# A change to a kernel

A Trainium2 kernel in raw Bass. Each change is traced through the code before it is run; then its result is given, and at the end why.

## The inputs

The reference program's inputs, by name, type and shape:

~~~text
L0_attn_hidden_states: float32 [16, 256, 256]
L0_attn_Wr: float32 [2048, 256]
L0_attn_Wk: float32 [2048, 256]
L0_attn_Wv: float32 [2048, 256]
L0_attn_Wo: float32 [256, 2048]
L0_attn_time_decay: float32 [16, 128]
L0_attn_time_first: float32 [16, 128]
L0_attn_time_mix_k: float32 [1, 1, 256]
L0_attn_time_mix_v: float32 [1, 1, 256]
L0_attn_time_mix_r: float32 [1, 1, 256]
L0_ffn_wq_gate: int32 [704, 256]
L0_ffn_s_gate: float32 [704]
L0_ffn_wq_up: int32 [704, 256]
L0_ffn_s_up: float32 [704]
L0_ffn_wq_down: int32 [256, 704]
L0_ffn_s_down: float32 [256]
L1_attn_w_qa: float32 [192, 256]
L1_attn_q_a_ln_w: float32 [192]
L1_attn_w_qb: float32 [3072, 192]
L1_attn_w_kva: float32 [128, 256]
L1_attn_kv_a_ln_w: float32 [64]
L1_attn_w_kvb: float32 [4096, 64]
L1_attn_w_o: float32 [256, 2048]
L1_ffn_router_w: float32 [32, 256]
L1_ffn_e_bias: float32 [32]
L1_ffn_W_gate: float32 [32, 256, 128]
L1_ffn_W_up: float32 [32, 256, 128]
L1_ffn_W_down: float32 [32, 128, 256]
L1_ffn_shared_gate: float32 [256, 256]
L1_ffn_shared_up: float32 [256, 256]
L1_ffn_shared_down: float32 [256, 256]
~~~

## The kernel

This version passes the check below. Parts that the changes do not touch are left out, as marked.

~~~python
import numpy as np
import concourse.bass as bass
from concourse import mybir
from contextlib import ExitStack
F32 = mybir.dt.float32
F32R = mybir.dt.float32r
BF16 = mybir.dt.bfloat16
U32 = mybir.dt.uint32
I32 = mybir.dt.int32
ALU = mybir.AluOpType
ACT = mybir.ActivationFunctionType
AX = mybir.AxisListType
P = 128
D = 256
KD = D // P
SEQ = 256
TOKENS = 16 * SEQ
# ... lines 18 to 46 left out
    def sem(self, name):
        self.sems.append(self.nc.alloc_semaphore(name=f"{self.phase}_{name}"))
        return self.sems[-1]
# ... lines 50 to 53 left out
def rwkv_phase(nc, x_t, x_tok, w_rkvo, decay, first_u, mixes, x1):
    with ExitStack() as ctx:
# ... lines 56 to 115 left out
        def _(sp):
# ... lines 117 to 119 left out
            def load_x(blk):
                for k in range(KD):
                    sp.dma_start(x_now(k), x_t[k * P:(k + 1) * P, bass.ds(blk * BLK, BLK)]
                                 .rearrange("p (s t) -> p s t", s=BS)).then_inc(x_in_done, 16)
# ... lines 124 to 129 left out
            load_x(0)
            for c in range(4):
                load_w(c)
            def body(blk, first, last):
# ... lines 134 to 136 left out
                if not last:
                    sp.wait_ge(shift_scaled, 3 * blk + 3)
                    sp.wait_ge(mixed_done, 3 * blk + 3)
                    load_x(blk + 1)
# ... lines 141 to 231 left out
        def _(dve):
            dve.wait_ge(consts_in, 48)
            nc.vector.tensor_scalar(mix_rest[:, :], mix[:, :], -1.0, 1.0, ALU.mult, ALU.add)\
# ... lines 235 to 237 left out
            def mix_now(blk, q):
                dve.wait_ge(shift_scaled, 3 * blk + q + 1)
                for k in range(KD):
                    m = mixed[:, q, k, :].rearrange("p (s t) -> p s t", s=BS)
                    last = nc.vector.scalar_tensor_tensor(m, x_now(k), mix[:, q * KD + k:q * KD + k + 1],
                                                          m, ALU.mult, ALU.add)
# ... lines 244 to 259 left out
            def layer_norm(blk):
                dve.wait_ge(step_out_done, CH * (blk + 1))
                dve.wait_ge(res_in, 16 * (blk + 1))
                for h in range(2):
                    last = nc.vector.tensor_tensor(x_res[:, 2 * h:2 * h + 2, :],
                                                   out_ps[h][:, :].rearrange("p (j d) -> p j d", d=D),
                                                   x_res[:, 2 * h:2 * h + 2, :], ALU.add)
# ... lines 267 to 276 left out
                nc.vector.tensor_scalar(var_eps[:, :], moments[:, :, 1], LN_EPS, None, ALU.add)\
# ... lines 278 to 290 left out
            def body(blk, first, last):
                for c in range(CH):
# ... lines 293 to 304 left out
                    for q in range(BS):
                        last_scan = nc.vector.tensor_tensor_scan(
# ... lines 307 to 309 left out
                            op0=ALU.mult, op1=ALU.add)
                    last_scan.then_inc(scan_done, 1)
                    dve.wait_ge(scan_done, n + 1)
                    nc.vector.scalar_tensor_tensor(key[:, c % 2, :].rearrange("p (s t) -> p s t", s=BS),
                                                   kv[:, :].rearrange("p (s t) -> p s t", s=BS),
                                                   bonus_u[:, c:c + 1], state[:, :, 0:SEQ],
                                                   ALU.mult, ALU.add).then_inc(wkv_done, 1)
# ... lines 317 to 352 left out
                n = CH * blk + c
                pe.wait_ge(o_high_done, n + 1)
                pe.wait_ge(o_low_done, n + 1)
                if c == 0 and not (isinstance(blk, int) and blk == 0):
                    pe.wait_ge(res_added, blk)
                for j in range(BT):
                    for i, (op, wp) in enumerate(PARTS):
                        last = nc.tensor.matmul(out_ps[j // 2][:, (j % 2) * D:(j % 2 + 1) * D],
                                                o_part[op][:, c % 2, j * P:(j + 1) * P],
                                                w_part[wp][:, c, 3 * D:4 * D],
                                                start=(c == 0 and i == 0 and j % 2 == 0),
                                                stop=(c == CH - 1 and i == 2),
                                                skip_group_check=True)
                last.then_inc(step_out_done, 1)
            def body(blk, first, last):
                for c in range(CH):
                    project(blk, c, first)
                    if c >= 2:
                        step_out(blk, c - 2)
                    elif not first:
                        step_out(blk - 1, CH - 2 + c)
            over_blocks(pe, body)
            step_out(NB - 1, CH - 2)
            step_out(NB - 1, CH - 1)
HID = 704
HC = -(-HID // P)
HPAD = HC * P
HTAIL = HID - (HC - 1) * P
ZERO_POINT = 128.0
E = 32
CAP = -(-5 * TOKENS // (4 * E))
CH2 = CAP // 2
# ... lines 385 to 391 stand in the diff
        s = Scope(nc, ctx, "ffn")
        ident = s.sb("ident", [P, P])
        empty = s.sb("empty", [P, ROW])
        code = s.sb("code", [P, 2, KD, HID], I32)
        code_down = s.sb("code_down", [P, HC, D], I32)
        centred = s.sb("centred", [P, 2, KD, HID])
        centred_down = s.sb("centred_down", [P, HC, D])
        w_part = [s.sb("w_high", [P, 2, KD, HPAD], F32R), s.sb("w_low", [P, 2, KD, HPAD], F32R)]
        wd_part = [s.sb("wd_high", [P, HC, D], F32R), s.sb("wd_low", [P, HC, D], F32R)]
        scale_hid = s.sb("scale_hid", [P, 2, HC])
        scale_out = s.sb("scale_out", [P, 2, D])
        x_rows = s.sb("x_rows", [P, BT, D])
        x_res = s.sb("x_res", [P, BT, D])
        xt_part = [s.sb("xt_high", [P, 2, KD, BLK], F32R), s.sb("xt_low", [P, 2, KD, BLK], F32R)]
        gate = s.sb("gate", [P, 2, BLK])
        hidden = s.sb("hidden", [P, 2, BLK])
        h_part = [s.sb("h_high", [P, 2, BLK], F32R), s.sb("h_low", [P, 2, BLK], F32R)]
        y_rows = s.sb("y_rows", [P, BT, D])
        x_out = s.sb("x_out", [P, BT, D])
        stats = s.sb("stats", [P, BT, 6])
        moments = s.sb("moments", [P, BT, 2])
        minus_half = s.sb("minus_half", [P, BT])
        var_eps = s.sb("var_eps", [P, BT])
        rstd = s.sb("rstd", [P, BT])
        hid_ps = [[s.ps(f"{q}{i}") for q in ("gate", "up")] for i in range(2)]
        out_ps = [s.ps("out0"), s.ps("out1")]
        xt_ps = [s.ps("xt0"), s.ps("xt1")]
        codes_in = s.sem("codes_in")
        empty_in = s.sem("empty_in")
        tables_zeroed = s.sem("tables_zeroed")
        consts_in = s.sem("consts_in")
        rows_in = s.sem("rows_in")
# ... lines 424 to 448 left out
        def _(sp):
# ... lines 450 to 461 left out
            def zero_tables(blk):
# ... lines 463 to 468 left out
                for a in range(SUMS):
                    sp.dma_start(sums_dram[a][at * P:end * P, :].rearrange("(b p) d -> p b d", p=P),
# ... lines 471 to 490 left out
            sp.wait_ge(tables_zeroed, 16 * (1 + SUMS) * NB)
# ... lines 492 to 540 left out
        def _(dve):
# ... lines 542 to 546 left out
            for part in range(2 * KD + 1):
# ... lines 548 to 552 left out
                nc.vector.tensor_scalar(out, src, -ZERO_POINT, None, ALU.add).then_inc(centred_done, 1)
# ... lines 554 to 564 left out
            def layer_norm(blk):
# ... lines 566 to 575 left out
                nc.vector.tensor_tensor(y_rows[:, :, :], y_rows[:, :, :], x_res[:, :, :], ALU.add).then_inc(res_added, 1)
# ... lines 577 to 585 left out
                nc.vector.tensor_scalar(var_eps[:, :], moments[:, :, 1], LN_EPS, None, ALU.add)\
# ... lines 587 to 738 left out
def attention_phase(nc, ident_dram, w_lat, w_heads, w_pe, ln_q, ln_kv, rope_q, rope_k, mask_dram,
                    router_w, e_bias, counts_dram, earlier_dram, tokens_dram, slots_dram, x2, x3):
    with ExitStack() as ctx:
# ... lines 742 to 782 left out
        earlier = s.sb("earlier", [P, P], BF16)
# ... lines 784 to 954 left out
        def _(pool):
# ... lines 956 to 961 left out
            def latent_rstd(n):
                pool.wait_ge(squared, n + 1)
                nc.gpsimd.tensor_scalar(mean_sq[:, :], mean_sq[:, :], RMS_EPS, None, ALU.add)\
# ... lines 965 to 970 left out
            def rope_sum(n, tile, c):
                pool.wait_ge(q_turned, n + 1)
                nc.gpsimd.tensor_tensor(
                    q_rows[:, tile, 8 * c:8 * c + 8, KVL:KVL + DR],
                    q_cos[:, c, :].rearrange("p (h d) -> p h d", d=DR),
                    q_sin[:, c, :].rearrange("p (h d) -> p h d", d=DR), ALU.add).then_inc(q_pe_done, 1)
# ... lines 977 to 1156 left out
        def _(dve):
# ... lines 1158 to 1202 left out
            def latent(n, t, ps=proj_ps):
# ... lines 1204 to 1218 left out
                nc.vector.tensor_tensor(k_rows[:, t, KVL:], k_turn[:, t, 0, :], k_turn[:, t, 1, :], ALU.add)\
# ... lines 1220 to 1240 left out
            def mask_scores(seq, v):
# ... lines 1242 to 1245 left out
                for i, h in enumerate(heads):
                    last = nc.vector.tensor_tensor_reduce(
# ... lines 1248 to 1250 left out
                        op0=ALU.add, op1=ALU.min, accum_out=least[:, v % 2, i:i + 1])
# ... lines 1252 to 1266 left out
            def add_residual(kind, seq):
# ... lines 1268 to 1273 left out
                nc.vector.tensor_tensor(row, turn_ps[n % TURN_BANKS][:, 0:D], x_res[:, seq % 2, tile, :], ALU.add)\
# ... lines 1275 to 1277 left out
            def layer_norm(seq):
# ... lines 1279 to 1283 left out
                nc.vector.tensor_scalar(var_eps[:, :], moments[:, :, 1], LN_EPS, None, ALU.add)\
# ... lines 1285 to 1294 left out
            def route_choice(seq, step):
# ... lines 1296 to 1298 left out
                if step == 0:
                    n = TURN_AT["logits", 0, seq]
                    dve.wait_ge(turn_high, SPLITS[n])
                    v.tensor_scalar(odds_sum[:, :, :], odds[:, :, :], 1.0, None, ALU.add).then_inc(turn_read, 1)
# ... lines 1303 to 1305 left out
                elif step == 2:
                    v.tensor_tensor(choice[:, :, :], score[:, :, :], bias[:, :, :], ALU.add).then_inc(chain, 1)
# ... lines 1308 to 1318 left out
                elif step == 6:
                    v.tensor_tensor(group_sum[:, :, :].rearrange("p t g -> p (t g)"), top1[:, :], top2[:, :],
                                    ALU.add).then_inc(chain, 1)
# ... lines 1322 to 1333 left out
                elif step == 10:
                    v.tensor_reduce(group_mask[:, :, :], in_group[:, :, :, :].rearrange("p t k g -> p t g k"),
                                    axis=AX.X, op=ALU.add).then_inc(chain, 1)
# ... lines 1337 to 1341 left out
                elif step == 12:
                    v.tensor_scalar(choice[:, :, :], choice[:, :, :], 0.0, None, ALU.add).then_inc(chain, 1)
# ... lines 1344 to 1355 left out
                elif step == 16:
                    v.tensor_tensor(pair_sum[:, :, :, :], chosen[:, :, 0:2, :], chosen[:, :, 2:4, :], ALU.add)\
                        .then_inc(chain, 1)
                elif step == 17:
                    v.tensor_tensor(member[:, :, :], pair_sum[:, :, 0, :], pair_sum[:, :, 1, :], ALU.add)\
                        .then_inc(chain, 1)
            def route_weight(seq, step):
                v = nc.vector
                dve.wait_ge(chain, ROUTER_LINKS * seq + step - 1)
                if step == 18:
                    v.tensor_tensor(member_score[:, :, :], member[:, :, :], score[:, :, :], ALU.mult)
                    v.tensor_tensor(both_member[:, :], member[:, 0, :], member[:, 1, :], ALU.add).then_inc(chain, 1)
                elif step == 19:
                    v.tensor_reduce(weight_sum[:, :], member_score[:, :, :], axis=AX.X, op=ALU.add)\
                        .then_inc(chain, 1)
                elif step == 20:
                    v.tensor_scalar(weight_sum[:, :], weight_sum[:, :], 1e-20, None, ALU.add).then_inc(chain, 1)
                elif step == 21:
                    v.reciprocal(weight_inv[:, :], weight_sum[:, :]).then_inc(chain, 1)
                elif step == 22:
                    v.tensor_scalar(x_out[:, seq % 2, :, IDCOL:ROW].rearrange("p t a -> p (t a)").bitcast(U32),
                                    token_f[:, :], float(seq * SEQ), None, ALU.add)
# ... lines 1378 to 1387 left out
            def route_slots(seq, step):
                v = nc.vector
                if step == 23:
                    dve.wait_ge(turn_read, TURN_AT["places", 0, seq] + 1)
                    v.tensor_tensor(members[:, :], members[:, :], both_member[:, :], ALU.add)
                    v.tensor_reduce(place_k[:, :, :], place_e[:, :, :, :], axis=AX.X, op=ALU.add)\
# ... lines 1394 to 1398 left out
                elif step == 25:
                    dve.wait_ge(chain, ROUTER_LINKS * seq + 24)
                    v.scalar_tensor_tensor(slot_f[:, :, :], best_at[:, :, 0:TOPK], float(CAP), place_k[:, :, :],
                                           ALU.mult, ALU.add).then_inc(chain, 1)
                elif step == 26:
                    dve.wait_ge(chain, ROUTER_LINKS * seq + 25)
                    v.scalar_tensor_tensor(slot_now[:, seq % 2, :].rearrange("p (t k) -> p t k", k=TOPK),
                                           full[:, :, :], PAST_END, slot_f[:, :, :], ALU.mult, ALU.add)\
# ... lines 1407 to 1696 left out
                        pe.wait_ge(q_turned, 4 * (seq + 2))
                    else:
                        pe.wait_ge(lat_scaled, 2 * (seq + 2) + 1)
                    latents(2 * (seq + 2) + (v - 8) // 2, (v - 8) // 2)
            def turn(kind, index, of):
                if kind in ("q0", "q1"):
                    transpose_q(of, int(kind[1]), index)
                elif kind == "k":
                    transpose_k(of)
                elif kind == "x":
                    transpose_x(of)
                elif kind == "cq":
                    transpose_cq(of)
                elif kind == "routed":
                    transpose_routed(of)
                elif kind == "logits":
                    logits(of)
                elif kind == "places":
                    places(of)
                else:
                    project_out(of, int(kind[1]))
            over_sequences(slot)
I = 128
SI = 256
SC = SI // P
UT = 2
UNIT = UT * P
UNITS = TOKENS // UNIT
RING = 8
WRING = 3
XRING = 4
SUMRING = 4
# ... lines 1729 to 1737 stand in the diff
        def both(name, shape):
            return [s.sb(name + "_high", shape, F32R), s.sb(name + "_low", shape, F32R)]
        ident = s.sb("ident", [P, P])
        ws_raw = s.sb("ws_raw", [P, 3, KD, SI])
        ws_part = both("ws", [P, 3, KD, SI])
        x_rows = s.sb("x_rows", [P, XRING, UT, D])
        xt_part = both("xt", [P, 2, KD, UNIT])
        gate = s.sb("gate", [P, SC, UNIT])
        hidden = s.sb("hidden", [P, SC, UNIT])
        h_part = both("h", [P, SC, UNIT])
        total = s.sb("total", [P, UT * UNITS, D])
        w_raw = s.sb("w_raw", [P, RING, EW])
        w_part = both("w", [P, WRING, EW])
        e_rows = s.sb("e_rows", [CH2, RING, 2, ROW])
        e_part = both("e", [P, 2, KD, CAP])
        e_gate = s.sb("e_gate", [P, 2, CAP])
        e_hidden = s.sb("e_hidden", [P, 2, CAP])
        eh_part = both("eh", [P, 2, CAP])
        y_rows = s.sb("y_rows", [CH2, RING, 2, D])
        y_in = s.sb("y_in", [P, SUMRING, SUMS, UT, D])
        x_out = s.sb("x_out", [P, OUTRING, UT, D])
        stats = s.sb("stats", [P, 2, UT, 6])
        moments = s.sb("moments", [P, 2, UT, 2])
        minus_half = s.sb("minus_half", [P, UT])
        var_eps = s.sb("var_eps", [P, 2, UT])
        rstd = s.sb("rstd", [P, 2, UT])
        shift = s.sb("shift", [P, 2, UT])
        xt_ps = s.ps("xt")
        gate_ps = s.ps("gate_ps")
        up_ps = s.ps("up_ps")
        down_ps = s.ps("down_ps")
        et_ps = s.ps("et")
        egate_ps = s.ps("egate")
        eup_ps = s.ps("eup")
        y_ps = s.ps("y")
        ident_in = s.sem("ident_in")
        ws_in = [s.sem("ws_in0"), s.sem("ws_in1")]
        consts_set = s.sem("consts_set")
        ws_high = s.sem("ws_high")
        ws_low = s.sem("ws_low")
        rows_in = [s.sem(f"rows_in{r}") for r in range(XRING)]
        transposed = s.sem("transposed")
        xt_high = s.sem("xt_high_done")
        xt_low = s.sem("xt_low_done")
        gate_ready = s.sem("gate_ready")
        up_ready = s.sem("up_ready")
        gate_done = s.sem("gate_done")
        hidden_done = s.sem("hidden_done")
        h_high = s.sem("h_high_done")
        h_low = s.sem("h_low_done")
        shared_done = s.sem("shared_done")
        total_done = s.sem("total_done")
        raw_in = [s.sem(f"raw_in{r}") for r in range(RING)]
        w_high = s.sem("w_high_done")
        w_low = s.sem("w_low_done")
        slots_in = [s.sem(f"slots_in{r}") for r in range(RING)]
        e_turned = s.sem("e_turned")
        e_high = s.sem("e_high_done")
        e_low = s.sem("e_low_done")
        e_gate_ready = s.sem("e_gate_ready")
        e_up_ready = s.sem("e_up_ready")
        e_gate_done = s.sem("e_gate_done")
        e_hidden_done = s.sem("e_hidden_done")
        eh_high = s.sem("eh_high_done")
        eh_low = s.sem("eh_low_done")
        y_ready = s.sem("y_ready")
# ... lines 1804 to 1810 stand in the diff
        var_done = s.sem("var_done")
        rstd_done = s.sem("rstd_done")
        shifted = s.sem("shifted")
        normed = s.sem("normed")
        stored = [s.sem(f"stored{r}") for r in range(OUTRING)]
        def unit_of(e):
            return HEAD + e // PACE, e % PACE
        def unit_rows(dram, u):
            return dram[u * UNIT:(u + 1) * UNIT, :].rearrange("(t p) d -> p t d", p=P)
        def tiles(u):
            return total[:, UT * u:UT * u + UT, :]
        block = ctx.enter_context(nc.Block())
        @block.sync
        def _(sp):
            def load_x(u):
                if u >= XRING:
                    sp.wait_ge(total_done, u - XRING + 1)
                sp.dma_start(x_rows[:, u % XRING, :, :], unit_rows(x3, u)).then_inc(rows_in[u % XRING], 16)
            def load_shared(i, a, b):
                at = KD * SI
                sp.dma_start(ws_raw[:, a:b, :, :].rearrange("p a k c -> p (a k c)"), w_shared[:, a * at:b * at])\
                    .then_inc(ws_in[i], 16)
            def load_w(e):
                if e >= RING:
                    sp.wait_ge(w_low, e - RING + 1)
                sp.dma_start(w_raw[:, e % RING, :], w_experts[e]).then_inc(raw_in[e % RING], 16)
            def load_slots(e):
                if e >= RING:
                    sp.wait_ge(e_turned, e - RING + 1)
                    for a in range(2):
                        sp.wait_ge(y_added[e % RING][a], 16 * (e // RING))
                sp.dma_start(e_rows[:, e % RING, :, :],
                             slots_dram[e * CAP:(e + 1) * CAP, :].rearrange("(a p) d -> p a d", p=CH2))\
                    .then_inc(slots_in[e % RING], 16)
            sp.dma_start(ident[:, :], ident_dram).then_inc(ident_in, 16)
            load_x(0)
            load_shared(0, 0, 2)
            load_slots(0)
            load_w(0)
            load_x(1)
            load_shared(1, 2, 3)
            load_slots(1)
            load_w(1)
            load_x(2)
            for e in range(2, RING):
                load_slots(e)
                load_w(e)
            load_x(3)
            for e in range(E):
                u, piece = unit_of(e)
                if piece == 0 and u - 1 + XRING < UNITS:
                    load_x(u - 1 + XRING)
                if e + RING < E:
# ... lines 1864 to 1871 stand in the diff
                for a in range(SUMS):
                    sp.dma_start(y_in[:, n % SUMRING, a, :, :], unit_rows(sums_dram[a], n))\
                        .then_inc(sums_in[n % SUMRING], 16)
            for r in range(RING):
                for a in range(2):
                    sp.wait_ge(y_added[r][a], 16 * (E // RING))
            for n in range(UNITS):
                load_sums(n)
            for r in range(OUTRING):
                sp.wait_ge(stored[r], 16 * (UNITS // OUTRING))
        @block.gpsimd
        def _(pool):
            nc.gpsimd.memset(minus_half[:, :], -0.5).then_inc(consts_set, 1)
# ... lines 1885 to 1913 stand in the diff
            def shared_weights(i, a, b):
                act.wait_ge(ws_in[i], 16)
                nc.scalar.activation(ws_part[0][:, a:b, :, :], ws_raw[:, a:b, :, :], ACT.Copy).then_inc(ws_high, 1)
            def x_high(u):
                act.wait_ge(transposed, u + 1)
                if u >= 2:
                    act.wait_ge(up_ready, u - 1)
                nc.scalar.activation(xt_part[0][:, u % 2, :, :], xt_ps[:, :].rearrange("p (k t) -> p k t", k=KD),
                                     ACT.Copy).then_inc(xt_high, 1)
            def shared_gate(u):
                act.wait_ge(gate_ready, u + 1)
                if u >= 1:
                    act.wait_ge(hidden_done, u)
                nc.scalar.activation(gate[:, :, :], gate_ps[:, :].rearrange("p (c t) -> p c t", c=SC), ACT.Silu)\
                    .then_inc(gate_done, 1)
            def shared_high(u):
                act.wait_ge(hidden_done, u + 1)
                if u >= 1:
                    act.wait_ge(shared_done, u)
                nc.scalar.activation(h_part[0][:, :, :], hidden[:, :, :], ACT.Copy).then_inc(h_high, 1)
            def weights_high(e):
                act.wait_ge(raw_in[e % RING], 16 * (e // RING + 1))
                if e >= WRING:
                    act.wait_ge(y_ready, e - WRING + 1)
                nc.scalar.activation(w_part[0][:, e % WRING, :], w_raw[:, e % RING, :], ACT.Copy)\
                    .then_inc(w_high, 1)
            def rows_high(e):
                act.wait_ge(e_turned, e + 1)
                if e >= 2:
                    act.wait_ge(e_up_ready, e - 1)
                nc.scalar.activation(e_part[0][:, e % 2, :, :],
                                     et_ps[:, 0:KD * CAP].rearrange("p (k c) -> p k c", c=CAP), ACT.Copy)\
                    .then_inc(e_high, 1)
            def expert_gate(e):
                act.wait_ge(e_gate_ready, e + 1)
                if e >= 2:
                    act.wait_ge(e_hidden_done, e - 1)
                nc.scalar.activation(e_gate[:, e % 2, :], egate_ps[:, 0:CAP], ACT.Silu).then_inc(e_gate_done, 1)
            def hidden_high(e):
                act.wait_ge(e_hidden_done, e + 1)
                if e >= 2:
                    act.wait_ge(y_ready, e - 1)
                nc.scalar.activation(eh_part[0][:, e % 2, :], e_hidden[:, e % 2, :], ACT.Copy).then_inc(eh_high, 1)
            def copy_y(e):
                act.wait_ge(y_ready, e + 1)
                if e >= RING:
                    for a in range(2):
                        act.wait_ge(y_added[e % RING][a], 16 * (e // RING))
                for a in range(2):
                    last = nc.scalar.activation(y_rows[:, e % RING, a, :], y_ps[0:CH2, a * D:(a + 1) * D], ACT.Copy,
                                                scale=e_rows[:, e % RING, a, D + e:D + e + 1])
                last.then_inc(y_copied, 1)
            x_high(0)
            shared_weights(0, 0, 2)
            rows_high(0)
            weights_high(0)
            shared_weights(1, 2, 3)
            shared_gate(0)
            shared_high(0)
            expert_gate(0)
            weights_high(1)
            hidden_high(0)
            rows_high(1)
            x_high(1)
            for e in range(E):
# ... lines 1979 to 2004 stand in the diff
                    act.wait_ge(stored[n % OUTRING], 16 * (n // OUTRING))
                for t in range(UT):
                    last = nc.scalar.activation(x_out[:, n % OUTRING, t, :], total[:, UT * n + t, :], ACT.Identity,
                                                scale=rstd[:, n % 2, t:t + 1], bias=shift[:, n % 2, t:t + 1])
                last.then_inc(normed, 1)
                act.wait_ge(normed, n + 1)
                act.dma_start(unit_rows(out, n), x_out[:, n % OUTRING, :, :]).then_inc(stored[n % OUTRING], 16)
            for n in range(UNITS):
                apply_norm(n)
        @block.vector
        def _(dve):
            def shared_weights(i, a, b):
                dve.wait_ge(ws_high, i + 1)
                nc.vector.tensor_tensor(ws_part[1][:, a:b, :, :], ws_raw[:, a:b, :, :],
                                        ws_part[0][:, a:b, :, :].bitcast(F32), ALU.subtract).then_inc(ws_low, 1)
            def x_low(u):
                dve.wait_ge(xt_high, u + 1)
                nc.vector.tensor_tensor(xt_part[1][:, u % 2, :, :], xt_ps[:, :].rearrange("p (k t) -> p k t", k=KD),
                                        xt_part[0][:, u % 2, :, :].bitcast(F32), ALU.subtract).then_inc(xt_low, 1)
            def shared_hidden(u):
                dve.wait_ge(up_ready, u + 1)
                dve.wait_ge(gate_done, u + 1)
                if u >= 1:
                    dve.wait_ge(h_low, u)
                nc.vector.tensor_tensor(hidden[:, :, :], up_ps[:, :].rearrange("p (c t) -> p c t", c=SC),
                                        gate[:, :, :], ALU.mult).then_inc(hidden_done, 1)
            def shared_low(u):
                dve.wait_ge(h_high, u + 1)
                nc.vector.tensor_tensor(h_part[1][:, :, :], hidden[:, :, :], h_part[0][:, :, :].bitcast(F32),
                                        ALU.subtract).then_inc(h_low, 1)
            def add_shared(u):
                dve.wait_ge(shared_done, u + 1)
                dve.wait_ge(rows_in[u % XRING], 16 * (u // XRING + 1))
                nc.vector.tensor_tensor(tiles(u), down_ps[:, :].rearrange("p (t d) -> p t d", d=D),
                                        x_rows[:, u % XRING, :, :], ALU.add).then_inc(total_done, 1)
            def weights_low(e):
                dve.wait_ge(w_high, e + 1)
                nc.vector.tensor_tensor(w_part[1][:, e % WRING, :], w_raw[:, e % RING, :],
                                        w_part[0][:, e % WRING, :].bitcast(F32), ALU.subtract).then_inc(w_low, 1)
            def rows_low(e):
                dve.wait_ge(e_high, e + 1)
                nc.vector.tensor_tensor(e_part[1][:, e % 2, :, :],
                                        et_ps[:, 0:KD * CAP].rearrange("p (k c) -> p k c", c=CAP),
                                        e_part[0][:, e % 2, :, :].bitcast(F32), ALU.subtract).then_inc(e_low, 1)
            def expert_hidden(e):
                dve.wait_ge(e_up_ready, e + 1)
                dve.wait_ge(e_gate_done, e + 1)
                if e >= 2:
                    dve.wait_ge(eh_low, e - 1)
                nc.vector.tensor_tensor(e_hidden[:, e % 2, :], eup_ps[:, 0:CAP], e_gate[:, e % 2, :], ALU.mult)\
                    .then_inc(e_hidden_done, 1)
            def hidden_low(e):
                dve.wait_ge(eh_high, e + 1)
                nc.vector.tensor_tensor(eh_part[1][:, e % 2, :], e_hidden[:, e % 2, :],
                                        eh_part[0][:, e % 2, :].bitcast(F32), ALU.subtract).then_inc(eh_low, 1)
            x_low(0)
            shared_weights(0, 0, 2)
            rows_low(0)
# ... lines 2063 to 2069 stand in the diff
            rows_low(1)
            x_low(1)
# ... lines 2072 to 2103 stand in the diff
                    nc.vector.bn_stats(stats[:, n % 2, t, :], total[:, UT * n + t, :]).then_inc(counted, 1)
                if n >= 2:
                    dve.wait_ge(normed, n - 1)
                dve.wait_ge(counted, UT * n + UT)
                for t in range(UT):
                    last = nc.vector.bn_aggr(moments[:, n % 2, t, :], stats[:, n % 2, t, :])
                last.then_inc(stats_done, 1)
                dve.wait_ge(stats_done, n + 1)
                nc.vector.tensor_scalar(var_eps[:, n % 2, :], moments[:, n % 2, :, 1], LN_EPS, None, ALU.add)\
                    .then_inc(var_done, 1)
            def shift_mean(n):
                dve.wait_ge(rstd_done, n + 1)
                nc.vector.scalar_tensor_tensor(shift[:, n % 2, :], moments[:, n % 2, :, 0], -1.0, rstd[:, n % 2, :],
                                               ALU.mult, ALU.mult).then_inc(shifted, 1)
            for n in range(UNITS):
                combine(n)
                if n > 0:
                    shift_mean(n - 1)
            shift_mean(UNITS - 1)
        @block.tensor
        def _(pe):
            def turn_x(u):
                if u == 0:
                    pe.wait_ge(ident_in, 16)
                pe.wait_ge(rows_in[u % XRING], 16 * (u // XRING + 1))
                if u >= 1:
                    pe.wait_ge(xt_low, u)
                for k in range(KD):
                    for j in range(UT):
                        last = nc.tensor.transpose(xt_ps[:, k * UNIT + j * P:k * UNIT + (j + 1) * P],
                                                   x_rows[:, u % XRING, j, k * P:(k + 1) * P], ident[:, :])
                last.then_inc(transposed, 1)
            def shared_in(u, b, bank, ready, read):
# ... lines 2137 to 2149 left out
            def shared_gate(u):
                shared_in(u, 0, gate_ps, gate_ready, gate_done)
            def shared_up(u):
                shared_in(u, 1, up_ps, up_ready, hidden_done)
            def shared_out(u):
                pe.wait_ge(h_low, u + 1)
                if u == 0:
                    pe.wait_ge(ws_low, 2)
                if u >= 1:
                    pe.wait_ge(total_done, u)
                for j in range(UT):
                    for c in range(SC):
                        for i, (hp, wp) in enumerate(PARTS):
                            last = nc.tensor.matmul(down_ps[:, j * D:(j + 1) * D],
                                                    h_part[hp][:, c, j * P:(j + 1) * P], ws_part[wp][:, 2, c, :],
                                                    start=(c == 0 and i == 0), stop=(c == SC - 1 and i == 2))
                last.then_inc(shared_done, 1)
            def expert_turn(e):
                pe.wait_ge(slots_in[e % RING], 16 * (e // RING + 1))
                if e >= 1:
                    pe.wait_ge(e_low, e)
                for k in range(KD):
                    for a in range(2):
                        at = k * CAP + a * CH2
                        last = nc.tensor.transpose(et_ps[:, at:at + CH2],
                                                   e_rows[:, e % RING, a, k * P:(k + 1) * P], ident[0:CH2, 0:CH2])
                last.then_inc(e_turned, 1)
            def expert_in(e):
                pe.wait_ge(e_low, e + 1)
                pe.wait_ge(w_low, e + 1)
                for b, (bank, ready, read) in enumerate(((egate_ps, e_gate_ready, e_gate_done),
                                                         (eup_ps, e_up_ready, e_hidden_done))):
                    if e >= 1:
                        pe.wait_ge(read, e)
                    for i, (wp, xp) in enumerate(PARTS):
                        for k in range(KD):
                            col = (b * KD + k) * I
                            last = nc.tensor.matmul(bank[:, 0:CAP], w_part[wp][:, e % WRING, col:col + I],
                                                    e_part[xp][:, e % 2, k, :],
                                                    start=(i == 0 and k == 0), stop=(i == 2 and k == KD - 1))
                    last.then_inc(ready, 1)
            def expert_out(e):
                pe.wait_ge(eh_low, e + 1)
                if e >= 1:
                    pe.wait_ge(y_copied, e)
                for a in range(2):
                    for i, (hp, wp) in enumerate(PARTS):
                        last = nc.tensor.matmul(y_ps[0:CH2, a * D:(a + 1) * D],
                                                eh_part[hp][:, e % 2, a * CH2:(a + 1) * CH2],
                                                w_part[wp][:, e % WRING, EIN:], start=(i == 0), stop=(i == 2))
                last.then_inc(y_ready, 1)
            turn_x(0)
            expert_turn(0)
            shared_gate(0)
            shared_up(0)
# ... lines 2205 to 2233 stand in the diff
    x3 = nc.dram_tensor("x3", (TOKENS, D), F32).ap()
    slots = nc.dram_tensor("slots", (SLOTROWS, ROW), F32).ap()
    sums = [nc.dram_tensor(f"sums{a}", (SUMROWS, D), F32).ap() for a in range(SUMS)]
    rwkv_phase(nc, a["x_t"], a["x"], a["rkvo"], a["decay"], a["first"], a["mixes"], x1)
    ffn_phase(nc, a["ident"], a["ffn_gate_up"], a["ffn_down"], a["ffn_s_gate_up"], a["ffn_s_down"], a["empty"], slots, sums,
              x1, x2)
    attention_phase(nc, a["ident"], a["mla_latent"], a["mla_heads"], a["mla_pe"], a["mla_ln_q"], a["mla_ln_kv"],
                    a["rope_q"], a["rope_k"], a["mask"], a["router_w"], a["e_bias"], a["counts"], a["earlier"],
                    a["tokens"], slots, x2, x3)
    moe_phase(nc, a["ident"], a["experts"], a["shared"], x3, slots, sums, out)
def constants():
    inv = np.float32(1.0) / np.float32(10000.0) ** (np.arange(0, DR, 2, dtype=np.float32) / np.float32(DR))
    angle = np.outer(np.arange(SEQ, dtype=np.float32), inv.astype(np.float32)).astype(np.float32)
    cos = np.cos(np.concatenate([angle, angle], 1))
    sin = np.sin(np.concatenate([-angle, angle], 1))
    rope = np.stack([cos, sin]).reshape(2, 2, P, DR).transpose(2, 0, 1, 3).astype(np.float32)
    later = np.triu(np.ones((P, P), np.float32), 1)
    return {
        "ident": np.eye(P, dtype=np.float32),
        "rope_k": rope,
        "rope_q": rope * np.float32((DN + DR) ** -0.5),
        "mask": np.concatenate([np.zeros((P, P), np.float32), later * np.float32(MASKED)], 1),
        "counts": np.tile(np.arange(E, dtype=np.float32), (P, 1)),
        "earlier": later,
        "tokens": np.arange(SEQ, dtype=np.float32).reshape(2, P).T,
        "empty": np.concatenate([np.zeros((P, IDCOL), np.uint32),
                                 (TOKENS + np.arange(P, dtype=np.uint32)).reshape(P, 1)], 1).view(np.float32),
    }
def layouts(t):
    x = t["L0_attn_hidden_states"].reshape(TOKENS, D)
    def by_chunk(w):
        return w.reshape(CH, P, KD, P).transpose(0, 3, 2, 1).reshape(CH, P, D)
    def by_part(w):
# ... lines 2267 to 2313 left out
~~~

## The check

Each version is built for the chip and then run in the instruction-level simulator with its race detector on. The run must end, and the outputs must be finite and agree with the reference within bounds. A version can fail by a data race, a semaphore race, a deadlock, NaN or inf, wrong values, a read of memory that it has not written, or a refusal by the build. The simulator fills memory that was never written with NaN and refuses most reads of bytes that still belong to an earlier tile. The race detector takes semaphore waits and drains, with what follows from them, as order. Queue order serves between TensorE's matmuls and transposes, except in the row-tile case below; on another engine it does not order a compute instruction's write after an earlier compute instruction's read, whatever the distance. It also counts as data races, when nothing orders them, two engines on one PSUM bank and 32-partition quadrant, reads included; two matmuls from different row tiles of one tiling mode into one bank and quadrant; and two Pool instructions in which different Q7 cores both read or both write the same 16 partitions, the cores being counted from each operand's start partition. A wait on an engine's compute instruction covers its earlier compute instructions. Most reads of SBUF or PSUM bytes last written under another tensor's name are refused, padding included.

## Change 1, to the kernel above

~~~diff
--- before.py
+++ after.py
@@ -385,7 +385,7 @@
 SLOTROWS = E * CAP
 ROW = D + E + 1
 IDCOL = D + E
-SUMS = 2
+SUMS = 1
 SUMROWS = TOKENS + P
 def ffn_phase(nc, ident_dram, wq_gate_up, wq_down, s_gate_up, s_down, empty_rows, slots_dram, sums_dram, x1, x2):
     with ExitStack() as ctx:
@@ -1729,9 +1729,8 @@
 OUTRING = 4
 EIN = 2 * KD * I
 EW = EIN + D
-PACE = 3
+PACE = 2
 HEAD = 1
-INNER = E // PACE + 1
 def moe_phase(nc, ident_dram, w_experts, w_shared, x3, slots_dram, sums_dram, out):
     with ExitStack() as ctx:
         s = Scope(nc, ctx, "moe")
@@ -1804,7 +1803,6 @@
         y_copied = s.sem("y_copied")
         y_added = [[s.sem(f"y_added{r}_{a}") for a in range(2)] for r in range(RING)]
         sums_in = [s.sem(f"sums_in{r}") for r in range(SUMRING)]
-        first_added = s.sem("first_added")
         all_added = s.sem("all_added")
         counted = s.sem("counted")
         stats_done = s.sem("stats_done")
@@ -1864,8 +1862,6 @@
                     load_w(e + RING)
                 if e >= 1 and e - 1 + RING < E:
                     load_slots(e - 1 + RING)
-            for u in range(HEAD + INNER - 1 + XRING, UNITS):
-                load_x(u)
             def load_sums(n):
                 if n >= SUMRING:
                     sp.wait_ge(counted, UT * (n - SUMRING + 1))
@@ -1885,29 +1881,22 @@
             pool.wait_ge(consts_set, 1)
             def add_rows(e):
                 pool.wait_ge(y_copied, e + 1)
+                if e >= 1:
+                    for a in range(2):
+                        pool.wait_ge(y_added[(e - 1) % RING][a], 16 * ((e - 1) // RING + 1))
                 for a in range(2):
-                    if e >= 1:
-                        pool.wait_ge(y_added[(e - 1) % RING][a], 16 * ((e - 1) // RING + 1))
                     nc.gpsimd.indirect_dma_start(
-                        sums_dram[a],
+                        sums_dram[0],
                         bass.IndirectOffsetOnAxis(e_rows[:, e % RING, a, IDCOL:ROW].bitcast(U32), 0),
                         y_rows[:, e % RING, a, :], None, bounds_check=SUMROWS - 1, oob_is_err=True,
                         compute_op=ALU.add).then_inc(y_added[e % RING][a], 16)
             for e in range(E):
                 add_rows(e)
-            def add_first(n):
-                pool.wait_ge(sums_in[n % SUMRING], 16 * SUMS * (n // SUMRING + 1))
-                pool.wait_ge(total_done, n + 1)
-                nc.gpsimd.tensor_tensor(tiles(n), y_in[:, n % SUMRING, 0, :, :], tiles(n), ALU.add)\
-                    .then_inc(first_added, 1)
             def rsqrt(n):
                 pool.wait_ge(var_done, n + 1)
                 nc.gpsimd.tensor_tensor(rstd[:, n % 2, :], var_eps[:, n % 2, :], minus_half[:, :], ALU.pow)\
                     .then_inc(rstd_done, 1)
-            add_first(0)
             for n in range(UNITS):
-                if n + 1 < UNITS:
-                    add_first(n + 1)
                 rsqrt(n)
         @block.scalar
         def _(act):
@@ -1979,26 +1968,20 @@
                 u, piece = unit_of(e)
                 if e >= 1:
                     copy_y(e - 1)
-                if piece == 2:
-                    x_high(u + 1)
+                if piece == 0 and e >= 1 and u < UNITS:
+                    x_high(u)
                 if e + 2 < E:
                     weights_high(e + 2)
                     rows_high(e + 2)
                 if e + 1 < E:
                     expert_gate(e + 1)
-                if piece == 0:
+                if piece == 0 and u < UNITS:
                     shared_gate(u)
-                if piece == 1:
+                if piece == 1 and u < UNITS:
                     shared_high(u)
                 if e + 1 < E:
                     hidden_high(e + 1)
             copy_y(E - 1)
-            x_high(HEAD + INNER)
-            for u in range(HEAD + INNER, UNITS):
-                shared_gate(u)
-                if u + 1 < UNITS:
-                    x_high(u + 1)
-                shared_high(u)
             def apply_norm(n):
                 act.wait_ge(shifted, n + 1)
                 if n >= OUTRING:
@@ -2063,7 +2046,6 @@
             weights_low(0)
             shared_weights(1, 2, 3)
             shared_hidden(0)
-            shared_low(0)
             expert_hidden(0)
             weights_low(1)
             hidden_low(0)
@@ -2072,32 +2054,23 @@
             for e in range(E):
                 u, piece = unit_of(e)
                 if piece == 0:
-                    add_shared(u - 1)
-                if piece == 2:
-                    shared_low(u)
+                    shared_low(u - 1)
+                    if e >= 1 and u < UNITS:
+                        x_low(u)
                 if e + 2 < E:
                     weights_low(e + 2)
                 if piece == 1:
-                    shared_hidden(u)
+                    add_shared(u - 1)
+                    if u < UNITS:
+                        shared_hidden(u)
                 if e + 2 < E:
                     rows_low(e + 2)
-                if piece == 2:
-                    x_low(u + 1)
                 if e + 1 < E:
                     expert_hidden(e + 1)
                     hidden_low(e + 1)
-            shared_low(HEAD + INNER - 1)
-            x_low(HEAD + INNER)
-            for u in range(HEAD + INNER, UNITS):
-                add_shared(u - 1)
-                if u + 1 < UNITS:
-                    x_low(u + 1)
-                shared_hidden(u)
-                shared_low(u)
-            add_shared(UNITS - 1)
             def combine(n):
-                dve.wait_ge(first_added, n + 1)
-                nc.vector.tensor_tensor(tiles(n), y_in[:, n % SUMRING, 1, :, :], tiles(n), ALU.add)\
+                dve.wait_ge(sums_in[n % SUMRING], 16 * (n // SUMRING + 1))
+                nc.vector.tensor_tensor(tiles(n), y_in[:, n % SUMRING, 0, :, :], tiles(n), ALU.add)\
                     .then_inc(all_added, 1)
                 dve.wait_ge(all_added, n + 1)
                 for t in range(UT):
@@ -2205,29 +2178,21 @@
             expert_in(0)
             expert_turn(1)
             turn_x(1)
-            shared_out(0)
             for e in range(E):
                 u, piece = unit_of(e)
                 if e + 2 < E:
                     expert_turn(e + 2)
-                if piece == 0:
-                    shared_gate(u)
-                if piece == 1:
+                if piece == 1 and u < UNITS:
                     shared_up(u)
                 if e + 1 < E:
                     expert_in(e + 1)
-                if piece == 1:
+                if piece == 0:
+                    if u < UNITS:
+                        shared_gate(u)
+                    shared_out(u - 1)
+                if piece == 1 and u + 1 < UNITS:
                     turn_x(u + 1)
-                if piece == 2:
-                    shared_out(u)
                 expert_out(e)
-            for u in range(HEAD + INNER, UNITS):
-                shared_gate(u)
-                shared_out(u - 1)
-                if u + 1 < UNITS:
-                    turn_x(u + 1)
-                shared_up(u)
-            shared_out(UNITS - 1)
 def rwkv_attention_moe_program(nc, a, out):
     x1 = nc.dram_tensor("x1", (TOKENS, D), F32).ap()
     x2 = nc.dram_tensor("x2", (TOKENS, D), F32).ap()
~~~

### Trace

1. The hunks in order.
- `SUMS` goes from 2 to 1: one `sums_dram` table, `y_in` halves, and `zero_tables`, `tables_zeroed` and `load_sums` follow.
- `PACE` goes from 3 to 2 and `INNER` is removed: `unit_of(e)` gives u = 1 + e//2, piece = e%2.
- The semaphore `first_added` is removed.
- SP: the tail `load_x` loop is removed.
- Pool: both halves scatter-add into `sums_dram[0]`, both `y_added` waits come before both DMAs, and `add_first` is removed.
- ACT: `x_high(u)` moves to piece 0, guards `u < UNITS` are added, and the tail is removed.
- DVE: `shared_low(0)` leaves the prologue, the loop is reordered, the tail is removed, and `combine` waits on `sums_in` and reads `y_in[..., 0]`.
- PE: `shared_out(0)` leaves the prologue, the loop is reordered, and the tail is removed.

2. Constants. TOKENS = 4096, UNIT = 256, UNITS = 16, E = 32, CAP = 5·4096/128 = 160, CH2 = 80. For e = 0..31, u runs 1..16.

3. Is every unit still covered? SP loads units 0..3 first, then `load_x(u + 3)` at piece 0 for u = 1..12, which gives 4..15. `turn_x` runs 0 and 1 in the prologue and `turn_x(u + 1)` for 2..15. `x_high`, `x_low`: 0 and 1, then 2..15. `shared_gate`, `shared_up`, `shared_high`, `shared_hidden`: 0, then 1..15. `shared_low`, `shared_out`, `add_shared` of u−1: 0..15. Each runs 16 times in order, so the n-th increment still names unit n−1.

4. The order per pair, e = 2m and 2m+1, u = m+1.
- PE even: turn(e+2), in(e+1), gate(u), sout(u−1), out(e). Odd: turn(e+2), up(u), in(e+1), turn_x(u+1), out(e).
- ACT even: copy_y(e−1), x_high(u), wh(e+2), rh(e+2), egate(e+1), sgate(u), hh(e+1). Odd: shigh(u) in place of x_high and sgate.
- DVE even: slow(u−1), x_low(u), wl(e+2), rl(e+2), ehid(e+1), hl(e+1). Odd: wl(e+2), add_shared(u−1), shid(u), rl(e+2), ehid, hl.

5. Does trip e = 0 close a cycle? DVE `shared_low(0)` needs `h_high` ≥ 1, from the ACT prologue. PE `expert_turn(2)` needs `e_low` ≥ 2, from the DVE prologue. `expert_in(1)` needs `e_low` 2, `w_low` 2, `e_gate_done` 1, `e_hidden_done` 1, all prologue. `shared_out(0)` needs `h_low` 1, DVE's first loop instruction. ACT `shared_gate(1)` needs `gate_ready` 2 and `hidden_done` 1. DVE `hidden_low(1)` needs `hidden_high(1)`, which sits behind that `shared_gate(1)`; PE reaches `shared_gate(1)` without `hidden_low(1)`. The waits inside `shared_in` are left out.

6. Trip e = 1. ACT `copy_y(0)` needs `expert_out(0)`. `weights_high(3)` needs `y_ready` 1. DVE `weights_low(3)` follows, then `add_shared(0)` (`shared_done` 1), then `shared_hidden(1)` (`up_ready` 2, `gate_done` 2, `h_low` 1). PE `expert_turn(3)` needs `rows_low(2)` from trip 0, then `shared_up(1)`, then `expert_in(2)` with `e_hidden_done` 2 from trip 0. `turn_x(2)` needs `xt_low` 2. ACT `shared_high(1)` needs `hidden_done` 2, and DVE reaches it before anything that ACT issues later. No cycle appears.

7. Trip e = 2 and the end. ACT `x_high(2)` needs `transposed` 3 and `up_ready` 1. DVE `shared_low(1)` then `x_low(2)` follow. PE `shared_out(1)` needs `h_low` 2 and `total_done` 1, both earlier in DVE's stream. At e = 30, u = 16: `shared_low(15)` and `shared_out(15)` run; `add_shared(15)` runs at e = 31.

8. SP against the loop. At e = 0, `load_x(4)` waits for `total_done` 1, given at DVE trip 1. That trip needs only experts up to 3, already loaded in the prologue. At e = 2m SP waits for DVE trip 2m+1, which needs weights up to 2m+3, while SP has issued up to 2m+7. The waits can be met.

9. Are the buffer reuses ordered? `x_high(u)` overwrites slot u%2 after `up_ready` ≥ u−1, the last reader for unit u−2. `turn_x(u)` waits `xt_low` ≥ u. `shared_hidden(u)` waits `h_low` ≥ u before it overwrites `hidden`. `shared_high(u)` waits `shared_done` ≥ u. `shared_low(u)` waits `h_high` ≥ u+1, which carries that order to `h_part[1]`. `down_ps` is guarded by `total_done` ≥ u. All of these waits are indexed by unit and survive the reordering.

10. What went with `add_first`? It held `pool.wait_ge(sums_in…)` and `pool.wait_ge(total_done, n + 1)`. The first is replaced by `dve.wait_ge(sums_in[n % SUMRING], 16 * (n // SUMRING + 1))`, which is right for one DMA per load. Slot reuse is held by `sp.wait_ge(counted, UT * (n - SUMRING + 1))`. The second has no replacement in `combine`.

11. Is `tiles(n)` ordered between `add_shared(n)`, which writes it, and `combine(n)`, which reads and rewrites it? Both are on DVE. The Trainium skill, "VectorE: DVE Perf Modes", warns that the pipeline drain does not make a same-engine read after write safe, so a semaphore chain is needed. `combine(n)` waits on `sums_in`. `load_sums` follows `sp.wait_ge(y_added[r][a], 64)`, hence `add_rows(31)`, hence `y_copied` 32, hence `y_ready` 32 from PE `expert_out(31)`.
- Through SP's `load_x(15)`: `total_done` ≥ 12 covers units 0..11.
- Through PE: `shared_out(15)` at e = 30 waits `total_done` ≥ 15, before `expert_out(30)`. This covers units 0..14.
- `expert_out(31)` waits `eh_low` 32, from `hidden_low(31)` at DVE trip 30, which precedes `add_shared(15)` at trip 31. This chain does not cover unit 15.

12. Is unit 15 covered otherwise? `add_shared(15)` is the last loop instruction on DVE. `combine(0)` then increments `all_added`, and `dve.wait_ge(all_added, 1)` waits on that later DVE instruction. A wait on an engine's compute instruction covers its earlier compute instructions, so `add_shared(15)` is complete long before `combine(15)`. The suspicion closes on that line.

13. The two accumulating DMAs of one expert now run together into `sums_dram[0]`. The Trainium skill, "DMA: Bandwidth & Descriptors", says that an accumulating DMA beside another write of the same bytes loses updates. Across experts, both DMAs of e wait for both of e−1 (e = 1: `y_added[0][a]` ≥ 16; e = 9: `y_added[0][a]` ≥ 32), so those are ordered. Within one expert a token holds one slot, so real rows differ.

14. Do the empty rows collide? `"empty"` carries the id `TOKENS + np.arange(P)`, one per partition, with SUMROWS = TOKENS + 128. Slots load as `"(a p) d -> p a d"` with p = 80, so half 0 is slot rows 160e..160e+79 and half 1 is the next 80. The fill of `slots_dram` is left out. The mean load is 4096·4/32 = 512 against CAP = 160, taking four chosen experts from step 16 of the router, so experts tend to be full. If rows are filled as r mod 128, only local rows 0..31 and 128..159 share ids, and both are empty only when an expert holds fewer than 32 tokens. A shared dummy row is therefore unlikely.

15. Independent of the data, both DMAs name the whole `sums_dram[0]` as destination, and no wait stands between a = 0 and a = 1. Whether the detector judges an indirect DMA by the whole tensor or by the rows indexed, the Trainium skill does not say. By the bytes touched there is no overlap.

16. Weighing. The schedule closes without a cycle, the counts match, and memory shrinks. The riskiest new access is the unordered pair of scatter-adds into `sums_dram[0]`; it is kept apart only by distinct indices in `e_rows[..., IDCOL:ROW]`, and across experts by the two `y_added` waits. The read of `tiles(15)` closes on `all_added`. No fault is certain on the printed lines; a data race on the sum table is the possible one. The forecast is a pass.

Verdict before the run: it passes the check (chance of passing: 66 in 100).

### Result

The version failed with a data race.

~~~text
RaceCondition: Single-core race (core 0)
READ(sums0) without proper synchronization with prior op WRITE(sums0) that updates moe_y_added2_0 to 16, but this READ only waited on moe_y_added2_0 >= 0. Both are SDMA packets (numbered per (queue, engine) ring, over the whole run, in the order their producers registered them): prior is packet #132 on SWDGE queue 0 (qPoolDynamic) engine 0; current is packet #133 on SWDGE queue 0 (qPoolDynamic) engine 0: same ring (engine 0), but no packet from #132 up to (not including) #133 carries DMB, and a bit on the later packet itself orders nothing before it. Remedy: DMB on the earlier packet (or one b [cut]
Prior Instruction I-27326 :  PL DMACopy out=[dt.float32@sums0_set:[[256, 4224], [1, 256]]] in=[dt.float32@moe_y_rows_set+1024:[[4096, 80], [1, 256]], dt.uint32@moe_e_rows_set+1444:[[4624, 80], [1, 1]], R[Pool_val_4223_27324]] queue=qPoolDynamic mode=Copy oob_is_err=True cce_op=AluOpType.add single_packet=False ant_dge_precooked=False  update:S[moe_y_added2_0]+=16
Current Instruction I-27329 :  PL DMACopy out=[dt.float32@sums0_set:[[256, 4224], [1, 256]]] in=[dt.float32@moe_y_rows_set+1280:[[4096, 80], [1, 256]], dt.uint32@moe_e_rows_set+1733:[[4624, 80], [1, 1]], R[Pool_val_4223_27327]] queue=qPoolDynamic mode=Copy oob_is_err=True cce_op=AluOpType.add single_packet=False ant_dge_precooked=False  update:S[moe_y_added2_1]+=16
~~~

## Trying a fix

Step 15 named the missing wait. Prior is expert 2's a = 0 scatter-add into sums0, raising moe_y_added2_0 to 16; current is its a = 1 scatter-add, waiting for 0. The second accumulate reads what the first wrote, so Pool must wait between them. The remedy text is cut.

~~~diff
--- before.py
+++ after.py
@@ -1886,4 +1886,6 @@
                         pool.wait_ge(y_added[(e - 1) % RING][a], 16 * ((e - 1) // RING + 1))
                 for a in range(2):
+                    if a == 1:
+                        pool.wait_ge(y_added[e % RING][0], 16 * (e // RING + 1))
                     nc.gpsimd.indirect_dma_start(
                         sums_dram[0],
~~~

The wait asks for 16 * (e // RING + 1), the count after this expert's first half, so expert 2 waits for 16 and expert 10 for 32. Only that earlier DMA must finish, so no cycle is added. The next increment of the same semaphore comes eight experts later, after the wait. Table count and memory stay as they are. A fault later in the reordered loop could still have been hidden, but its printed waits close. Chance of passing: 87 in 100.

The patched version passed the check.

The run confirms that the wait closes the race and that nothing it hid fails the check; the patched version was not run on a chip. It does not show which rows met: the message gives each DMA the whole of `sums0`. The patch cures the fault and keeps the single table. It gives up the overlap of one expert's two scatter-adds, including where their rows differ. `add_rows` is the only printed place that accumulates into `sums_dram`.

## Why change 1 failed

An accumulating DMA reads its destination and writes it later, and a shared ring does not order a read after an earlier write. The Trainium skill, "DMA: Bandwidth & Descriptors", names the completion semaphore as the author's ordering.

Before the change, `SUMS = 2` and `sums_dram[a]` gave each half its own tensor, and each waited for the same half of the previous expert.

Harm on a chip is unsettled: lost addends reach the output only through a token row, since `load_sums` never loads rows from `TOKENS` up.

The trace in hindsight. Steps 13 to 15 reached the unordered pair and then dismissed it. Step 14 argued "The mean load is 4096·4/32 = 512 against CAP = 160 … so experts tend to be full". The arithmetic holds, but a mean does not bound any one of 32 experts, and the routing depends on the data. The step also rested on an assumed fill, "If rows are filled as r mod 128".

Step 15 turned that "unlikely" into a fact: "By the bytes touched there is no overlap." No printed line shows this. The printed code showed one destination, no wait between a = 0 and a = 1, and 128 spare ids for 160 slots. With no line closing the suspicion, step 16 should have forecast the race.

Step 12's closure for `tiles(15)` holds in the patched version's run: `combine` still has no wait on `total_done`, and the check passes.

To carry over. When a change points two accumulating indirect DMAs at one DRAM table, look for a wait on the first's completion semaphore before the second. Where nothing orders the two, every index, those of empty slots included, must be shown distinct from the code; an average load shows nothing.
